# A change to a kernel

A Trainium2 kernel in raw Bass. Each change is traced through the code before it is run; then its result is given, and at the end why.

## The inputs

The reference program's inputs, by name, type and shape:

~~~text
L0_attn_hidden_states: float32 [1, 4096, 256]
L0_attn_position_embeddings: float32 [25, 256]
L0_attn_Wq: float32 [256, 256]
L0_attn_Wk: float32 [256, 256]
L0_attn_Wv: float32 [256, 256]
L0_attn_Wpost: float32 [256, 256]
L0_attn_Wrel: float32 [256, 256]
L0_attn_per_dim_scale: float32 [32]
L0_ffn_norm_weight: float32 [256]
L0_ffn_router_weight: float32 [8, 256]
L0_ffn_gate_up_weight: float32 [8, 1408, 256]
L0_ffn_down_weight: float32 [8, 256, 704]
L0_ffn_residual_alpha: float32 []
~~~

## The kernel

This version passes the check below. Parts that the changes do not touch are left out, as marked.

~~~python
from contextlib import ExitStack
import numpy as np
import concourse.bass as bass
from concourse import mybir
ALU = mybir.AluOpType
ACT = mybir.ActivationFunctionType
F32 = mybir.dt.float32
F32R = mybir.dt.float32r
I32 = mybir.dt.int32
AX_X = mybir.AxisListType.X
P = 128
T, D = 4096, 256
KD = D // P
H, DH = 8, 32
HC = P // DH
CHUNK, PAST = 12, 12
CTX = CHUNK + PAST
NPOS = CTX + 1
SOFTCAP = 50.0
Q_SCALE = DH ** -0.5 / np.log(2.0)
K_SCALE = np.log(1.0 + np.e) / np.log(2.0)
LN_EPS, RMS_EPS = 1e-5, 1e-6
GB = 9
GQ = GB * CHUNK
GK = GQ + PAST
NWIN = 3
NG = -(-(-(-T // CHUNK)) // GB)
LASTT = T - (NG - 1) * GQ
NODD, NEVEN = GB // 2, GB - GB // 2
HK = GK // 2
ORDER = list(range(-1, GB, 2)) + list(range(0, GB, 2))
HV = DH + 1
E, HID = 8, 704
TT = T // P
NB = (2 * T + E * (P - 1)) // P
HALF = HID // 2
HCH = -(-HID // P)
HIDP = HCH * P
GU_COLS = KD * 2 * HID
WC = GU_COLS + HCH * D
NRING = 3
HI, LO = 0, 1
PASSES = ((HI, HI), (HI, LO), (LO, HI))
NPC = 4
PC = WC // NPC
NST = 5
NXG = 5
LPE = 2 * NPC
PCS = 2 * NPC
OOB = 2 * T
ALPHA_LO, ALPHA_HI = -0.5, 2.0
C_ID, C_TRI, C_ONE, C_IOTA = 0, P, 2 * P, 3 * P
C_MASK = 4 * P
C_TOK = C_MASK + GQ
C_OOB = C_TOK + TT
C_BLK = C_OOB + 1
C_EXP = C_BLK + NB
NC = C_EXP + E
def constants():
# ... lines 60 to 66 left out
    before = blk[PAST:][None, :] - blk[:, None]
    c[:GK, C_MASK:C_MASK + GQ] = (before >= 0) & (before <= 1)
    c[:, C_TOK:C_TOK + TT] = P * np.arange(TT)[None, :] + p[:, None] + 1
    c[:, C_OOB] = OOB + 1 + p
    c[:, C_BLK:C_BLK + NB] = P * np.arange(NB)[None, :]
    c[:, C_EXP:C_EXP + E] = np.arange(E)[None, :]
    return c
def program(nc, x, pos_t, wq, wk, wv, wpost, wrel, dim_scale, norm_w, router_t, w_raw, alpha, const_d,
            xn_d, base_d, nrm_d, bd_d, w_split, out):
    with ExitStack() as ctx:
        cursor = [-(-nc.sbuf_base // 32) * 32]
        def sb(name, shape, dt=F32, at=None):
            n = 4 * int(np.prod(shape[1:]))
            if at is None:
                at = cursor[0]
                cursor[0] += -(-n // 32) * 32
            return nc.alloc_sbuf_tensor_at(name, shape, dt, offset=at)
        def sem(name):
            return ctx.enter_context(nc.semaphore(name))
        psum = ctx.enter_context(nc.psum_tensor("psum", [P, 8, 512], F32))
        const = sb("const", [P, NC])
        att_w = sb("att_w", [P, 4, KD, D])
        WQ, WK, WV, WP = range(4)
# ... lines 90 to 101 left out
        iota = const[:, C_IOTA:C_IOTA + P]
        mask = const[0:GK, C_MASK:C_MASK + GQ]
        ring_at = cursor[0]
        w_ring = sb("w_ring", [P, NRING, 2, WC], F32R)
# ... lines 106 to 110 left out
        def tile8(i):
            return spare[:, i, :].rearrange("p (t e) -> p t e", e=E)
        sizes = dict(win=(NWIN + 1) * D, xnT=2 * KD * GK, qT=KD * GQ, qd=3 * H * GQ, kT=3 * KD * GK, bd=2 * H * NPOS,
                     shb=2 * H * CTX, rep=H * GK, unused=776, v1=4 * H * HV, ex=2 * H * GQ, base=3 * D, o=D, oT=KD * GQ,
                     res=2 * D)
        arena_at = cursor[0]
        arena = sb("arena", [P, sum(sizes.values())])
        at, off = {}, 0
        for name, n in sizes.items():
            at[name] = arena[:, off:off + n]
            off += n
        win = at["win"].rearrange("p (b d) -> p b d", b=NWIN + 1)
        base = at["base"].rearrange("p (b d) -> p b d", b=3)
        xnT = at["xnT"].rearrange("p (b k n) -> p b k n", b=2, k=KD)
# ... lines 125 to 136 left out
        def ffn(name, shape, dt=F32):
            at = fcur[0]
            fcur[0] += 4 * int(np.prod(shape[1:]))
            return sb(name, shape, dt, at=at)
        xT = ffn("xT", [P, 2, 2, KD, P], F32R)
        hT = ffn("hT", [P, 2, 2, HCH, P], F32R)
# ... lines 143 to 162 left out
        NOH = 6
# ... lines 164 to 195 left out
        s_tab = sem("s_tab")
        s_rel = sem("s_rel")
        s_qs = sem("s_qs")
        s_ini = sem("s_ini")
        s_win = [sem(f"s_win{i}") for i in range(NWIN + 1)]
        s_xr = [sem(f"s_xr{i}") for i in range(3)]
        s_t = sem("s_t")
        s_te = sem("s_te")
        s_q = sem("s_q")
        s_k = sem("s_k")
        s_v = sem("s_v")
        s_qe = sem("s_qe")
        s_ke = sem("s_ke")
        s_ve = sem("s_ve")
        s_bd = sem("s_bd")
        s_bde = sem("s_bde")
        s_bdw = [sem(f"s_bdw{i}") for i in range(2)]
        s_band = [sem(f"s_band{i}") for i in range(2)]
        s_s = sem("s_s")
        s_th = sem("s_th")
        s_ex = sem("s_ex")
        s_mk = sem("s_mk")
        s_pv = sem("s_pv")
        s_rc = sem("s_rc")
        s_rep = sem("s_rep")
        s_o = sem("s_o")
        s_ot = sem("s_ot")
        s_ote = sem("s_ote")
        s_po = sem("s_po")
        s_r2 = sem("s_r2")
        s_out = [sem(f"s_out{i}") for i in range(2)]
        s_g = [sem(f"s_g{i}") for i in range(NXG)]
        s_xt = sem("s_xt")
        s_xte = sem("s_xte")
        s_xtl = sem("s_xtl")
        s_gt = sem("s_gt")
        s_up = sem("s_up")
        s_sg = sem("s_sg")
        s_h = sem("s_h")
        s_ht = sem("s_ht")
        s_hta = sem("s_hta")
        s_htb = sem("s_htb")
        s_dn = sem("s_dn")
        s_y = sem("s_y")
        s_sc = sem("s_sc")
        s_pad = sem("s_pad")
        TPS = 3
        S_A = -(-TT // TPS) + 1
        S_HOT = S_A + 3
        S_OH = S_HOT + 4
        OPS = 5
        S_TAB = S_OH + -(-2 * TT // OPS)
        XCH = TT // 4
        def window(g):
            return g % NWIN if g < NG - 1 else NWIN
        def query_rows(dram, g):
            t0 = g * GQ
            if g < NG - 1:
                odd = dram[t0:t0 + 2 * NODD * CHUNK, :].rearrange("(i a c) d -> i a c d", a=2, c=CHUNK)[:, 1]
                even = dram[t0 - PAST:t0 + GQ, :] if g else None
                if g:
                    even = even.rearrange("(i a c) d -> i a c d", a=2, c=CHUNK)[:, 1]
                    return [(odd, 0, NODD * CHUNK), (even, NODD * CHUNK, NEVEN * CHUNK)]
            pairs = (min(GQ, T - t0)) // (2 * CHUNK)
            both = dram[t0:t0 + pairs * 2 * CHUNK, :].rearrange("(i a c) d -> i a c d", a=2, c=CHUNK)
            tail = dram[t0 + pairs * 2 * CHUNK:min(t0 + GQ, T), :]
            return [(both[:, 1], 0, pairs * CHUNK), (both[:, 0], NODD * CHUNK, pairs * CHUNK),
                    (tail, (NODD + pairs) * CHUNK, tail.shape[0])]
        def stores(g, b):
            return sum(len(query_rows(out, i)) for i in range(g + 1) if i % 2 == b)
        def piece(n):
            return E - 1 - n // NPC, slice(n % NPC * PC, (n % NPC + 1) * PC)
        NSPL = E * NPC
        XN_PER = 4
        S_SPL = 8
        def xn_tiles(s):
            return range(XCH + XN_PER * s, min(XCH + XN_PER * (s + 1), TT)) if s >= 0 else range(XCH)
        def base_tiles(g):
            return xn_tiles(g + 2) if g >= 0 else range(XCH + 2 * XN_PER)
        def pieces(s):
            def upto(n):
                return min(max(0, (n - S_SPL) * 6 // 5), NSPL)
            return range(upto(s), upto(s + 1))
        def x_bank(b):
            return 7 if b else 2
        block = ctx.enter_context(nc.Block())
        @block.sync
        def _(sp):
            s_done = [0]
            for i in range(HC):
                sp.dma_start(q_scale[DH * i:DH * (i + 1), 1:2], dim_scale).then_inc(s_dim, 16)
            for i in range(4):
                sp.dma_start(x_all[:, i * XCH:(i + 1) * XCH, :],
                             x[i * XCH * P:(i + 1) * XCH * P, :].rearrange("(t p) d -> p t d", p=P)).then_inc(s_x[i], 16)
                if i == 0:
                    sp.dma_start(const[:, :], const_d).then_inc(s_const, 16)
            sp.dma_start(nwb[:, :], norm_w.to_broadcast([P, D])).then_inc(s_small, 16)
            sp.dma_start(al[:, 0:1], alpha.to_broadcast([P, 1])).then_inc(s_small, 16)
            sp.dma_start(rt_w[:, :, :], router_t.rearrange("(k p) e -> p k e", p=P)).then_inc(s_small, 16)
            sp.dma_start(pos_s[:, :, :], pos_t.rearrange("(k p) e -> p k e", p=P)).then_inc(s_small, 16)
            sp.dma_start(wrel_s, wrel.rearrange("(k p) e -> p k e", p=P)).then_inc(s_small, 16)
            for i, w in enumerate((wq, wk, wv, wpost)):
                sp.dma_start(att_w[:, i, :, :], w.rearrange("(k p) e -> p k e", p=P)).then_inc(s_attw, 16)
            def rows4(dram, i):
                return dram[i * XCH * P:(i + 1) * XCH * P, :].rearrange("(t p) d -> p t d", p=P)
            def store_xn(i):
                sp.wait_ge(s_xn, (i + 1) * XCH)
                sp.dma_start(rows4(xn_d, i), xn_all[:, i * XCH:(i + 1) * XCH, :]).then_inc(s_xnst[i], 16)
            def store_base(i):
                sp.wait_ge(s_bs, (i + 1) * XCH)
                sp.dma_start(rows4(base_d, i), base_all[:, i * XCH:(i + 1) * XCH, :]).then_inc(s_bsst[i], 16)
            def rows_stored(done, g):
                for i in range(4):
                    if max(g * GQ - PAST, 0) < (i + 1) * XCH * P and (g + 1) * GQ > i * XCH * P:
                        sp.wait_ge(done[i], 16)
            def store_normed(i):
                sp.wait_ge(s_nrm, (i + 1) * XCH)
                sp.dma_start(nrm_d[i * XCH * P:(i + 1) * XCH * P, :].rearrange("(t p) d -> p t d", p=P),
                             x_all[:, i * XCH:(i + 1) * XCH, :]).then_inc(s_nrmst, 16)
            def load_window(g):
                b = window(g)
                if g >= NWIN and b < NWIN:
                    sp.wait_ge(s_t, g - NWIN + 1)
                rows_stored(s_xnst, g)
                t0 = g * GQ - PAST
                if 0 < g < NG - 1:
                    src = xn_d[t0:t0 + GK, :].rearrange("(i a c) d -> a i c d", a=2, c=CHUNK)
                    for a in range(2):
                        sp.dma_start(win[a * HK:(a + 1) * HK, b, :], src[a]).then_inc(s_win[b], 16)
                    return
                for src, row, n in query_rows(xn_d, g):
                    sp.dma_start(win[PAST + row:PAST + row + n, b, :], src).then_inc(s_win[b], 16)
                if g:
                    sp.dma_start(win[0:PAST, b, :], xn_d[t0:t0 + PAST, :]).then_inc(s_win[b], 16)
            def load_base(g):
                if g >= 3:
                    sp.wait_ge(s_r2, g - 2)
                rows_stored(s_bsst, g)
                for src, row, n in query_rows(base_d, g):
                    sp.dma_start(base[row:row + n, g % 3, :], src).then_inc(s_xr[g % 3], 16)
            def flat_out(g):
                sp.wait_ge(s_bde, g + 1)
                sp.dma_start(bd_d[g], bd[0:GQ, g % 2, :, :].rearrange("q n h -> q (n h)")).then_inc(s_bdw[g % 2], 16)
            def shift_in(g):
                b = g % 2
                sp.wait_ge(s_bdw[b], 16 * (g // 2 + 1))
                if g >= 2:
                    sp.wait_ge(s_rep, g - 1)
                src = bd_d[g].rearrange("(n c) f -> n (c f)", c=CHUNK)[:, 0:CHUNK * CTX * H].rearrange(
                    "n (c f) -> n c f", c=CHUNK)
                r, half = NODD * CHUNK, PAST * H
                dst = shifted[:, b, :, :, :].rearrange("q a n h -> q (a n h)")
                sp.dma_start(dst[0:r, 0:half], src[0:NODD, :, half:2 * half]).then_inc(s_band[b], 16)
                sp.dma_start(dst[0:r, half:2 * half], src[0:NODD, :, 0:half]).then_inc(s_band[b], 16)
                sp.dma_start(dst[r:GQ, :], src[NODD:GB]).then_inc(s_band[b], 16)
            def load_raw(n):
                if n < NSPL:
                    e, cols = piece(n)
                    if n >= NST:
                        sp.wait_ge(s_spl, n - NST + 1)
                    sp.dma_start(stage[:, n % NST, :], w_raw[e, :, cols]).then_inc(s_raw[n % NST], 16)
            def store_split(n):
                e, cols = piece(n)
                if e >= 2:
                    sp.wait_ge(s_spl, n + 1)
                    sp.dma_start(w_split[e, :, :, cols], w_ring[:, e % 2, :, cols].bitcast(F32)).then_inc(s_wst[n % PCS], 16)
            def load_expert(e, i):
                before = (e - 2) * LPE + i
                if before:
                    sp.wait_ge(s_w, 16 * before)
                half, cols = i // NPC, slice(i % NPC * PC, (i % NPC + 1) * PC)
                sp.dma_start(w_ring[:, e % NRING, half, cols].bitcast(F32), w_split[e, :, half, cols]).then_inc(s_w, 16)
# ... lines 368 to 375 left out
            for s in range(NG + 4):
# ... lines 377 to 383 left out
                if 4 <= s:
                    g = s - 4
                    sp.wait_ge(s_r2, g + 1)
                    for dst, row, n in query_rows(out, g):
                        sp.dma_start(dst, res[row:row + n, g % 2, :]).then_inc(s_out[g % 2], 16)
# ... lines 389 to 400 left out
                if s == S_TAB + 1:
                    sp.wait_ge(s_tab, 6)
                    sp.wait_ge(s_nrmst, 16 * 4)
                    for i in range(PCS):
                        sp.wait_ge(s_wst[i], 16 * (NSPL - 2 * NPC) // PCS)
                for i in range(2 * (s - S_TAB - 1), 2 * (s - S_TAB)):
                    if 0 <= i < LPE:
# ... lines 408 to 417 left out
        def _(pool):
            def add_base(t):
                pool.wait_ge(s_xn, t + 1)
                pool.tensor_tensor(base_all[:, t, :], x_all[:, t, :], xn_all[:, t, :], ALU.add).then_inc(s_bs, 1)
            def split(n):
                e, cols = piece(n)
                hi, lo = w_ring[:, e % 2, HI, cols], w_ring[:, e % 2, LO, cols]
                pool.wait_ge(s_hi, n + 1)
                pool.tensor_tensor(lo, stage[:, n % NST, :], hi.bitcast(F32), ALU.subtract).then_inc(s_spl, 1)
            def gather(b):
                if b >= NXG:
                    pool.wait_ge(s_xt, b - NXG + 1)
                pool.indirect_dma_start(
                    out=xg[:, b % NXG, :], out_offset=None, in_=nrm_d,
                    in_offset=bass.IndirectOffsetOnAxis(ap=gat_i[:, b:b + 1], axis=0),
                    bounds_check=T - 1, oob_is_err=False).then_inc(s_g[b % NXG], 16)
            for t in base_tiles(-1):
                add_base(t)
            for g in range(NG):
# ... lines 437 to 442 left out
                pool.wait_ge(s_ex, g + 1)
                pool.tensor_tensor(ex[0:GK, g % 2, :, :], ex[0:GK, g % 2, :, :],
                                   mask.rearrange("p (a n) -> p a n", a=1).to_broadcast([GK, H, GQ]),
                                   ALU.mult).then_inc(s_mk, 1)
                for t in base_tiles(g):
                    add_base(t)
                for n in pieces(g + 2):
                    split(n)
            def scatter(b):
                pool.wait_ge(s_y, b + 1)
                pool.wait_ge(s_sc, 16 * b)
                pool.indirect_dma_start(
                    out=out, out_offset=bass.IndirectOffsetOnAxis(ap=sca_i[:, b:b + 1], axis=0),
                    in_=y[:, b % 2, :], in_offset=None, bounds_check=T - 1, oob_is_err=False,
                    compute_op=ALU.add).then_inc(s_sc, 16)
            for b in range(4, NXG):
                gather(b)
            for i in range(2):
                pool.wait_ge(s_out[i], 16 * stores(NG - 1, i))
            for b in range(NB):
                if b + NXG < NB:
                    gather(b + NXG)
                scatter(b)
            pool.wait_ge(s_sc, 16 * NB)
        @block.scalar
        def _(act):
            act.wait_ge(s_qs, 1)
            act.activation(q_scale[:, 3:4], q_scale[:, 2:3], ACT.Exp, scale=-1.0).then_inc(s_ea, 1)
            act.wait_ge(s_qs, 2)
            act.activation(q_scale[:, 5:6], q_scale[:, 4:5], ACT.Ln).then_inc(s_ea, 1)
            act.wait_ge(s_st, 1)
            act.activation(small[:, 0, :], small[:, 1, :], ACT.Sqrt).then_inc(s_sq, 1)
            act.wait_ge(s_st, 2)
            act.activation(small[:, 3, :], small[:, 4, :], ACT.Sqrt).then_inc(s_sq, 1)
            def normed_evac(t):
                if t < TT:
                    act.wait_ge(s_nt, t + 1)
                    if t >= 2:
                        act.wait_ge(s_lg, t - 1)
                    act.activation(nrmT[:, t % 2, :, :], psum[:, 3, D:2 * D].rearrange("p (k n) -> p k n", k=KD),
                                   ACT.Copy).then_inc(s_nte, 1)
            def round_x(b):
                act.wait_ge(s_xt, b + 1)
                if b >= 2:
                    act.wait_ge(s_up, b - 1)
                loaded = act.value_load(blk_load[0:1, b:b + 1], min_val=16 * LPE, max_val=16 * LPE * (E - 2))
                act.wait_ge(s_w, loaded)
                act.activation(xT[:, b % 2, HI, :, :], psum[:, x_bank(b), 0:D].rearrange("p (k n) -> p k n", k=KD),
                               ACT.Copy).then_inc(s_xte, 1)
            act.wait_ge(s_qs, 3)
            for s in range(-1, NG + 4):
                tile = TPS * (s - 1) if 1 <= s < S_A else TT
                if s == S_A + 1:
                    act.wait_ge(s_ra, 1)
                    act.activation(tile8(2), tile8(1), ACT.Exp).then_inc(s_ea, 1)
                if 0 <= s < NG:
                    act.wait_ge(s_q, s + 1)
                    q_ps = psum[:, 2, D:D + KD * GQ].rearrange("p (k n) -> p k n", k=KD)
                    if s:
                        act.wait_ge(s_bd, s)
                    act.activation(qT[:, :, :], q_ps, ACT.Copy, scale=q_scale[:, 0:1])
                    if s == 0:
                        act.wait_ge(s_ini, 4)
                    if s >= 3:
                        act.wait_ge(s_s, s - 2)
                    for i in range(HC):
                        r = slice(DH * i, DH * (i + 1))
                        ins = act.activation(q_diag[r, s % 3, :, i, :], q_ps[r], ACT.Copy, scale=q_scale[r, 0:1])
                    ins.then_inc(s_qe, 1)
                    act.wait_ge(s_v, s + 1)
                    if s >= 4:
                        act.wait_ge(s_pv, s - 3)
                    act.activation(v1[0:GK, s % 4, :, 0:DH], psum[0:GK, 5, 0:D].rearrange("p (h n) -> p h n", h=H),
                                   ACT.Copy).then_inc(s_ve, 1)
                normed_evac(tile)
                if 0 <= s + 1 < NG:
                    act.wait_ge(s_t, s + 2)
                    if s + 1 >= 2:
                        act.wait_ge(s_v, s)
                    act.activation(xnT[:, (s + 1) % 2, :, :],
                                   psum[:, 2, 0:KD * GK].rearrange("p (k n) -> p k n", k=KD), ACT.Copy).then_inc(s_te, 1)
                normed_evac(tile + 1)
                if 0 <= s - 2 < NG:
                    g = s - 2
                    act.wait_ge(s_s, g + 1)
                    sc = psum[0:GK, 0:2, 0:HC * GQ]
                    act.activation(sc, sc, ACT.Tanh, scale=1.0 / SOFTCAP).then_inc(s_th, 1)
                    act.wait_ge(s_th, g + 1)
                    if g >= 2:
                        act.wait_ge(s_pv, g - 1)
                    act.activation(ex[0:GK, g % 2, :, :].rearrange("p (a h) n -> p a (h n)", a=2), sc, ACT.Exp, scale=SOFTCAP).then_inc(s_ex, 1)
                normed_evac(tile + 2)
                if s == NG:
                    round_x(0)
            for b in range(NB + 1):
                if 0 <= b < NB:
                    act.wait_ge(s_gt, b + 1)
                    if b >= 2:
                        act.wait_ge(s_h, b - 1)
                    act.activation(sg[:, b % 2, :].rearrange("p (a n) -> p a n", a=2), psum[:, 0:2, 0:HALF],
                                   ACT.Silu).then_inc(s_sg, 1)
                if b + 1 < NB:
                    round_x(b + 1)
                if 0 <= b - 1 < NB:
                    act.wait_ge(s_ht, b)
                    if b - 1 >= 2:
                        act.wait_ge(s_dn, b - 2)
                    act.activation(hT[:, (b - 1) % 2, HI, :, :].rearrange("p (a k) n -> p a (k n)", a=2),
                                   psum[:, 4:6, 0:3 * P], ACT.Copy).then_inc(s_hta, 1)
        @block.vector
        def _(dve):
            chain = [0]
            def link(ins):
                chain[0] += 1
                ins.then_inc(s_rt, 1)
                dve.wait_ge(s_rt, chain[0])
            def row(i, shape):
                return small[:, i, :].rearrange("p (t a) -> p t a", a=1).to_broadcast(shape)
            S8 = [P, TT, E]
            dve.memset(v1[:, :, :, DH:HV], 1.0).then_inc(s_ini, 1)
            dve.memset(q_diag[:, :, :, :, :].rearrange("p b k h n -> p (b k h n)"), 0.0).then_inc(s_ini, 1)
            dve.memset(win[:, 0, :], 0.0).then_inc(s_ini, 1)
            dve.memset(win[:, NWIN, :], 0.0).then_inc(s_ini, 1)
            link(dve.memset(rel_bd[:, :, :, :], 0.0))
            dve.wait_ge(s_dim, 16 * HC)
            link(dve.tensor_scalar(q_scale[:, 6:7], q_scale[:, 1:2], -1.0, None, ALU.mult))
            dve.tensor_tensor(q_scale[:, 2:3], q_scale[:, 1:2], q_scale[:, 6:7], ALU.max).then_inc(s_qs, 1)
            dve.wait_ge(s_ea, 1)
            dve.tensor_scalar(q_scale[:, 4:5], q_scale[:, 3:4], 1.0, None, ALU.add).then_inc(s_qs, 1)
            dve.wait_ge(s_ea, 2)
            dve.wait_ge(s_qs, 2)
            link(dve.tensor_scalar(q_scale[:, 6:7], q_scale[:, 4:5], -1.0, None, ALU.add))
            link(dve.tensor_scalar(q_scale[:, 7:8], q_scale[:, 6:7], 0.0, None, ALU.is_equal))
            link(dve.tensor_tensor(q_scale[:, 6:7], q_scale[:, 6:7], q_scale[:, 7:8], ALU.add))
            link(dve.reciprocal(q_scale[:, 6:7], q_scale[:, 6:7]))
            link(dve.scalar_tensor_tensor(out=q_scale[:, 6:7], in0=q_scale[:, 5:6], scalar=q_scale[:, 6:7],
                                          in1=q_scale[:, 7:8], op0=ALU.mult, op1=ALU.add))
            link(dve.tensor_tensor(q_scale[:, 6:7], q_scale[:, 6:7], q_scale[:, 3:4], ALU.mult))
            link(dve.scalar_tensor_tensor(out=q_scale[:, 6:7], in0=q_scale[:, 1:2], scalar=0.0,
                                          in1=q_scale[:, 6:7], op0=ALU.max, op1=ALU.add))
            dve.tensor_scalar(q_scale[:, 0:1], q_scale[:, 6:7], float(Q_SCALE), None, ALU.mult).then_inc(s_qs, 1)
            for t in range(TT):
                if t % XCH == 0:
                    dve.wait_ge(s_x[t // XCH], 16)
                ins = dve.bn_stats(st6[:, t, :], x_all[:, t, :])
            link(ins)
            for t in range(TT):
                ins = dve.bn_aggr(mv[:, t, :], st6[:, t, :])
            link(ins)
            mean, var = mv[:, :, 0], mv[:, :, 1]
            dve.tensor_scalar(small[:, 1, :], var, LN_EPS, None, ALU.add).then_inc(s_st, 1)
            dve.wait_ge(s_sq, 1)
            link(dve.reciprocal(small[:, 2, :], small[:, 0, :]))
            def layernorm(t):
                dve.tensor_scalar(xn_all[:, t, :], x_all[:, t, :], mean[:, t:t + 1], small[:, 2, t:t + 1],
                                  ALU.subtract, ALU.mult).then_inc(s_xn, 1)
            for t in xn_tiles(-1):
                layernorm(t)
            link(dve.tensor_tensor(small[:, 5, :], small[:, 2, :], small[:, 2, :], ALU.mult))
            link(dve.tensor_tensor(small[:, 5, :], small[:, 5, :], var, ALU.mult))
            dve.tensor_scalar(small[:, 4, :], small[:, 5, :], RMS_EPS, None, ALU.add).then_inc(s_st, 1)
# ... lines 604 to 607 left out
            def normed(t):
                dve.wait_ge(s_bs, t + 1)
                dve.tensor_scalar(x_all[:, t, :], x_all[:, t, :], mean[:, t:t + 1], small[:, 6, t:t + 1],
                                  ALU.subtract, ALU.mult).then_inc(s_n1, 1)
                dve.wait_ge(s_n1, t + 1)
                dve.tensor_tensor(x_all[:, t, :], x_all[:, t, :], nwb, ALU.mult).then_inc(s_nrm, 1)
            def round_piece(n):
                e, cols = piece(n)
                if n == 0:
                    for i in range(4):
                        dve.wait_ge(s_xnst[i], 16)
                        dve.wait_ge(s_bsst[i], 16)
                if n >= PCS:
                    dve.wait_ge(s_wst[n % PCS], 16 * (n // PCS))
                dve.wait_ge(s_raw[n % NST], 16 * (n // NST + 1))
                dve.tensor_copy(w_ring[:, e % 2, HI, cols], stage[:, n % NST, :]).then_inc(s_hi, 1)
# ... lines 624 to 628 left out
            def routing():
                dve.wait_ge(s_lg, TT)
                link(dve.tensor_copy(tile8(0), psum[:, 3, 0:TT * E].rearrange("p (t e) -> p t e", e=E)))
                link(dve.tensor_reduce(small[:, 0, :], tile8(0), AX_X, ALU.max))
                dve.tensor_tensor(tile8(1), tile8(0), row(0, S8), ALU.subtract).then_inc(s_ra, 1)
                yield
# ... lines 635 to 639 left out
                def choose(prob, best, hot):
                    link(dve.tensor_reduce(small[:, best, :], prob, AX_X, ALU.max))
                    link(dve.tensor_tensor(tile8(8), prob, row(best, S8), ALU.is_equal))
                    link(dve.scalar_tensor_tensor(out=tile8(9), in0=tile8(8), scalar=-float(E), in1=eidx,
                                                  op0=ALU.mult, op1=ALU.add))
                    link(dve.tensor_reduce(small[:, 7, :], tile8(9), AX_X, ALU.min))
                    link(dve.tensor_scalar(small[:, 7, :], small[:, 7, :], float(E), None, ALU.add))
                    link(dve.tensor_tensor(hot, eidx, row(7, S8), ALU.is_equal))
# ... lines 648 to 653 left out
                yield
                link(dve.tensor_scalar(al[:, 1:2], al[:, 0:1], ALPHA_LO, ALPHA_HI, ALU.max, ALU.min))
                link(dve.tensor_tensor(small[:, 2, :], small[:, 0, :], small[:, 1, :], ALU.add))
                link(dve.reciprocal(small[:, 2, :], small[:, 2, :]))
# ... lines 658 to 666 left out
                yield
                link(dve.tensor_scalar(e8i[:, 0, :], tile8(14)[:, TT - 1, :], float(P - 1), float(P), ALU.add, ALU.max))
                link(dve.tensor_scalar(e8i[:, 1, :], e8i[:, 0, :], 7, 7, ALU.logical_shift_right, ALU.logical_shift_left))
                link(dve.tensor_copy(e8[:, 0, :], e8i[:, 1, :]))
# ... lines 671 to 694 left out
                link(dve.tensor_reduce(bef[:, 0, :], be[:, :, :], AX_X, ALU.add))
                link(dve.tensor_scalar(bef[:, 0, :], bef[:, 0, :], float(E - 1), None, ALU.min))
                link(dve.tensor_scalar(bef[:, 3, :], bef[:, 0, :], -1.0, 1.0, ALU.add, ALU.max))
                dve.tensor_scalar(blk_load[:, :], bef[:, 3, :], 16.0 * LPE, None, ALU.mult).then_inc(s_tab, 1)
                link(dve.tensor_scalar(bef[:, 1, :], bef[:, 0, :], float(NRING), -float(NRING), ALU.is_ge, ALU.mult))
# ... lines 700 to 717 left out
                dve.tensor_copy(slot_w[:, :], psum[:, 3, NB:2 * NB]).then_inc(s_tab, 1)
                link(dve.tensor_scalar(tab[:, 1, :], tab[:, 0, :], -1.0, 0.0, ALU.add, ALU.max))
                dve.tensor_copy(gat_i[:, :], tab[:, 1, :]).then_inc(s_tab, 1)
                link(dve.tensor_scalar(tab[:, 2, :], tab[:, 0, :], 0.0, const[:, C_OOB:C_OOB + 1], ALU.is_equal,
# ... lines 722 to 725 left out
            def rest_x(b):
                dve.wait_ge(s_xte, b + 1)
                dve.tensor_tensor(xT[:, b % 2, LO, :, :], psum[:, x_bank(b), 0:D].rearrange("p (k n) -> p k n", k=KD),
                                  xT[:, b % 2, HI, :, :].bitcast(F32), ALU.subtract).then_inc(s_xtl, 1)
# ... lines 730 to 732 left out
            for s in range(NG + 4):
                for t in range(TPS * s, min(TPS * (s + 1), TT)):
                    normed(t)
                for t in xn_tiles(s):
# ... lines 737 to 751 left out
                if s < NG:
                    dve.wait_ge(s_k, s + 1)
                    if s >= 3:
                        dve.wait_ge(s_s, s - 2)
                    dve.tensor_scalar(kT[:, s % 3, :, :], psum[:, 4, 0:KD * GK].rearrange("p (k n) -> p k n", k=KD),
                                      float(K_SCALE), None, ALU.mult).then_inc(s_ke, 1)
                if 0 <= s - 3 < NG:
# ... lines 759 to 768 left out
                if 0 <= s - 4 < NG:
# ... lines 770 to 774 left out
                        dve.wait_ge(s_out[g % 2], 16 * stores(g - 2, g % 2))
                    dve.tensor_tensor(res[0:GQ, g % 2, :], psum[0:GQ, 7, 0:D], base[0:GQ, g % 3, :],
                                      ALU.add).then_inc(s_r2, 1)
                if s < NG:
                    dve.wait_ge(s_bd, s + 1)
                    if s >= 2:
                        dve.wait_ge(s_bdw[s % 2], 16 * (s // 2))
                    dve.tensor_copy(bd[0:GQ, s % 2, :, :],
                                    psum[0:GQ, 4, D:D + H * NPOS].rearrange("p (h n) -> p n h", h=H)).then_inc(s_bde, 1)
                if 0 <= s - 3 < NG:
                    g = s - 3
                    dve.wait_ge(s_ot, g + 1)
                    if g:
                        dve.wait_ge(s_po, g)
                    dve.tensor_copy(oT[:, :, :], psum[:, 6, 0:KD * GQ].rearrange("p (k n) -> p k n", k=KD)).then_inc(s_ote, 1)
                if s == NG:
                    rest_x(0)
            for i in range(2):
                dve.memset(hb[:, i, HID:HIDP], 0.0).then_inc(s_pad, 1)
            for b in range(NB + 2):
                if b < NB:
                    dve.wait_ge(s_up, b + 1)
                    dve.wait_ge(s_sg, b + 1)
                    if b >= 2:
                        dve.wait_ge(s_ht, b - 1)
                    dve.tensor_tensor(hb[:, b % 2, 0:HID].rearrange("p (a n) -> p a n", a=2), psum[:, 2:4, 0:HALF],
                                      sg[:, b % 2, :].rearrange("p (a n) -> p a n", a=2), ALU.mult).then_inc(s_h, 1)
                if b + 1 < NB:
                    rest_x(b + 1)
                if 0 <= b - 1 < NB:
                    dve.wait_ge(s_hta, b)
                    dve.tensor_tensor(hT[:, (b - 1) % 2, LO, :, :].rearrange("p (a k) n -> p a (k n)", a=2),
                                      psum[:, 4:6, 0:3 * P],
                                      hT[:, (b - 1) % 2, HI, :, :].bitcast(F32).rearrange("p (a k) n -> p a (k n)", a=2),
                                      ALU.subtract).then_inc(s_htb, 1)
                if 0 <= b - 2 < NB:
                    g = b - 2
                    dve.wait_ge(s_dn, g + 1)
                    if g >= 2:
                        dve.wait_ge(s_sc, 16 * (g - 1))
                    dve.tensor_scalar(y[:, g % 2, :], psum[:, 6, 0:D], slot_w[:, g:g + 1], None, ALU.mult).then_inc(s_y, 1)
        @block.tensor
        def _(pe):
            def mm(out_ap, lhs, rhs, first, last):
                return pe.matmul(out_ap, lhs, rhs, start=first, stop=last)
            pe.wait_ge(s_small, 16 * 5)
            pe.wait_ge(s_const, 16)
            for m in range(KD):
                for k in range(KD):
                    ins = mm(psum[:, 6, m * NPOS:(m + 1) * NPOS], wrel_s[:, k, m * P:(m + 1) * P], pos_s[:, k, :],
                             k == 0, k == KD - 1)
            ins.then_inc(s_rel, 1)
            def logits(t):
                if 1 <= t <= TT:
                    u = t - 1
                    pe.wait_ge(s_nte, u + 1)
                    for k in range(KD):
                        ins = mm(psum[:, 3, u * E:(u + 1) * E], nrmT[:, u % 2, k, :], rt_w[:, k, :], k == 0, k == KD - 1)
                    ins.then_inc(s_lg, 1)
                if t < TT:
                    pe.wait_ge(s_nrm, t + 1)
                    for k in range(KD):
                        ins = pe.transpose(psum[:, 3, D + k * P:D + (k + 1) * P], x_all[:, t, k * P:(k + 1) * P], ident)
                    ins.then_inc(s_nt, 1)
            def count():
                pe.wait_ge(s_cnt, 1)
                hot = spare[:, 12, :]
                mm(psum[:, 3, 0:TT * E], tri, hot, True, True).then_inc(s_cnt, 1)
                mm(psum[:, 3, TT * E:2 * TT * E], ones, hot, True, True).then_inc(s_cnt, 1)
            def tables(first, last):
                for n in range(first, min(last, 2 * TT)):
                    pe.wait_ge(s_oh, n + 1)
                    mm(psum[:, 3, 0:2 * NB], oh[:, n % NOH, :], ohb[:, n % NOH, :, :].rearrange("p a n -> p (a n)"),
                       n == 0, n == 2 * TT - 1).then_inc(s_inv, 1)
            def turn(g):
                b = window(g)
                loads = sum(len(query_rows(xn_d, i)) + (i > 0) if i in (0, NG - 1) else 2
                            for i in range(g + 1) if window(i) == b)
                pe.wait_ge(s_win[b], 16 * loads)
                if g:
                    pe.wait_ge(s_qe, g)
                for k in range(KD):
                    ins = pe.transpose(psum[:, 2, k * GK:(k + 1) * GK], win[0:GK, b, k * P:(k + 1) * P],
                                       ident[0:GK, 0:GK])
                ins.then_inc(s_t, 1)
            def turn_x(b):
                pe.wait_ge(s_g[b % NXG], 16 * (b // NXG + 1))
                if b:
                    pe.wait_ge(s_xtl, b)
                for k in range(KD):
                    ins = pe.transpose(psum[:, x_bank(b), k * P:(k + 1) * P], xg[:, b % NXG, k * P:(k + 1) * P], ident)
                ins.then_inc(s_xt, 1)
            slots = [None] * NB
            def gate_up(b):
                slots[b] = pe.value_load(blk_slot[0:1, b:b + 1], min_val=0, max_val=NRING - 1)
                pe.wait_ge(s_xtl, b + 1)
                for j in (0, 1, 2, 3) if b else (2, 3, 0, 1):
                    if b and j == 0:
                        pe.wait_ge(s_sg, b)
                    if b and j == 2:
                        pe.wait_ge(s_h, b)
                    if not b and j == 0:
                        pe.wait_ge(s_ex, NG)
                    for k in range(KD):
                        for px, pw in PASSES:
                            first = (k * 2 * HID) + j * HALF
                            w = w_ring[:, bass.ds(slots[b], 1), pw, first:first + HALF].rearrange("p s n -> p (s n)")
                            ins = mm(psum[:, j, 0:HALF], xT[:, b % 2, px, k, :], w,
                                     k == 0 and (px, pw) == PASSES[0], k == KD - 1 and (px, pw) == PASSES[-1])
                    if b and j == 1:
                        ins.then_inc(s_gt, 1)
                    if not b and j == 3:
                        ins.then_inc(s_up, 1)
                ins.then_inc(s_up if b else s_gt, 1)
            def turn_h(b):
                pe.wait_ge(s_h, b + 1)
                if b:
                    pe.wait_ge(s_hta, b)
                    pe.wait_ge(s_htb, b)
                for c in range(HCH):
                    ins = pe.transpose(psum[:, 4 + c // 3, (c % 3) * P:(c % 3 + 1) * P], hb[:, b % 2, c * P:(c + 1) * P],
                                       ident)
                ins.then_inc(s_ht, 1)
            def down(b):
                pe.wait_ge(s_hta, b + 1)
                pe.wait_ge(s_htb, b + 1)
                if b:
                    pe.wait_ge(s_y, b)
                for c in range(HCH):
                    for ph, pw in PASSES:
                        first = GU_COLS + c * D
                        w = w_ring[:, bass.ds(slots[b], 1), pw, first:first + D].rearrange("p s n -> p (s n)")
                        ins = mm(psum[:, 6, 0:D], hT[:, b % 2, ph, c, :], w,
                                 c == 0 and (ph, pw) == PASSES[0], c == HCH - 1 and (ph, pw) == PASSES[-1])
                ins.then_inc(s_dn, 1)
            def values(g):
                pe.wait_ge(s_mk, g + 1)
                pe.wait_ge(s_ve, g + 1)
                if g:
                    pe.wait_ge(s_ote, g)
                for h in range(H):
                    ins = mm(psum[0:GQ, 6, h * HV:(h + 1) * HV], ex[0:GK, g % 2, h, :], v1[0:GK, g % 4, h, :],
                             True, True)
                ins.then_inc(s_pv, 1)
            def project(g):
                pe.wait_ge(s_ote, g + 1)
                if g:
                    pe.wait_ge(s_r2, g)
                for k in range(KD):
                    ins = mm(psum[0:GQ, 7, 0:D], oT[:, k, :], att_w[:, WP, k, :], k == 0, k == KD - 1)
                ins.then_inc(s_po, 1)
            def scores(g):
                pe.wait_ge(s_rep, g + 1)
                if g:
                    pe.wait_ge(s_ex, g)
                for k in range(KD):
                    for i in range(HC):
                        pe.matmul(psum[0:GK, k, i * GQ:(i + 1) * GQ],
                                  spread[0:GQ, HC * k + i, :, :, :].rearrange("p a r n -> p (a r n)"),
                                  ident[0:GQ, 0:GQ], start=i == 0, stop=False, is_transpose=True)
                    ins = mm(psum[0:GK, k, 0:HC * GQ], kT[:, g % 3, k, :],
                             q_diag[:, g % 3, k, :, :].rearrange("p h n -> p (h n)"), False, True)
                ins.then_inc(s_s, 1)
            def turn_out(g):
                pe.wait_ge(s_o, g + 1)
                for k in range(KD):
                    ins = pe.transpose(psum[:, 6, k * GQ:(k + 1) * GQ],
                                       o_sb[0:GQ, HC * k:HC * (k + 1), :].rearrange("p h n -> p (h n)"),
                                       ident[0:GQ, 0:GQ])
                ins.then_inc(s_ot, 1)
            pe.wait_ge(s_attw, 64)
            pe.wait_ge(s_qs, 3 + KD * HC)
            pe.wait_ge(s_ini, 4)
            turn(0)
            for s in range(NG + 4):
                tile = TPS * (s - 1) if 1 <= s <= S_A else TT + 1
                if s == S_HOT:
                    count()
                if s > S_OH:
                    tables(OPS * (s - S_OH - 1), OPS * (s - S_OH))
                if s < NG:
                    src = xnT[:, s % 2, :, :]
                    pe.wait_ge(s_te, s + 1)
                    if s:
                        pe.wait_ge(s_qe, s)
                    for m in range(KD):
                        for k in range(KD):
                            ins = mm(psum[:, 2, D + m * GQ:D + (m + 1) * GQ], att_w[:, WQ, k, m * P:(m + 1) * P],
                                     src[:, k, PAST:GK], k == 0, k == KD - 1)
                    ins.then_inc(s_q, 1)
                    if s:
                        pe.wait_ge(s_bde, s)
                    for m in range(KD):
                        for k in range(KD):
                            ins = mm(psum[:, 4, m * GK:(m + 1) * GK], att_w[:, WK, k, m * P:(m + 1) * P],
                                     src[:, k, :], k == 0, k == KD - 1)
                    ins.then_inc(s_k, 1)
                    if s:
                        pe.wait_ge(s_ve, s)
                    for k in range(KD):
                        ins = mm(psum[0:GK, 5, 0:D], src[:, k, :], att_w[:, WV, k, :], k == 0, k == KD - 1)
                    ins.then_inc(s_v, 1)
                logits(tile)
                if s + 1 < NG:
                    turn(s + 1)
                if s >= NG and s - 2 < NG:
                    scores(s - 2)
                if s == NG:
                    pe.wait_ge(s_tab, 6)
                    pe.wait_ge(s_nrmst, 16 * 4)
                    pe.wait_ge(s_te, NG)
                    pe.wait_ge(s_qe, NG)
                    turn_x(0)
                if s == NG + 2:
                    pe.wait_ge(s_spl, NSPL)
                    gate_up(0)
                if 0 <= s - 3 < NG:
                    values(s - 3)
                if 0 <= s - 4 < NG:
                    project(s - 4)
                logits(tile + 1)
                if s < NG:
                    pe.wait_ge(s_qe, s + 1)
                    pe.wait_ge(s_ke, s + 1)
                    for k in range(KD):
                        ins = mm(psum[0:GQ, 4, 256 + k * HC * NPOS:256 + (k + 1) * HC * NPOS], qT[:, k, :],
                                 rel_bd[:, k, :, :].rearrange("p h n -> p (h n)"), True, True)
# ... lines 1002 to 1005 left out
                if 0 <= s - 3 < NG:
                    turn_out(s - 3)
            pe.wait_ge(s_r2, NG)
            pe.wait_ge(s_pad, 2)
            for b in range(NB + 2):
# ... lines 1011 to 1018 left out
def weights(gate_up, down):
    w = np.zeros((E, P, WC), gate_up.dtype)
    w[:, :, :GU_COLS] = gate_up.reshape(E, 2 * HID, KD, P).transpose(0, 3, 2, 1).reshape(E, P, GU_COLS)
    dn = np.zeros((E, D, HIDP), down.dtype)
    dn[:, :, :HID] = down
    w[:, :, GU_COLS:] = dn.reshape(E, D, HCH, P).transpose(0, 3, 2, 1).reshape(E, P, HCH * D)
    return w
def kernel(**inputs):
    import concourse.bacc as _bacc
    from concourse.bass_utils import run_bass_kernel_spmd as _run
    def arr(name):
        return np.asarray(inputs[name])
    def turned(a, *axes):
        return np.ascontiguousarray(np.transpose(a, axes))
    arrays = {
        "x": np.ascontiguousarray(arr("L0_attn_hidden_states").reshape(T, D)),
# ... lines 1035 to 1048 left out
    args = [nc.dram_tensor("in_" + n, a.shape, mybir.dt.from_np(a.dtype), kind="ExternalInput").ap() for n, a in arrays.items()]
    args.append(nc.dram_tensor("xn_d", (T, D), F32, kind="Internal").ap())
    args.append(nc.dram_tensor("base_d", (T, D), F32, kind="Internal").ap())
    args.append(nc.dram_tensor("nrm_d", (T, D), F32, kind="Internal").ap())
    args.append(nc.dram_tensor("bd_d", (NG, GQ, NPOS * H), F32, kind="Internal").ap())
    args.append(nc.dram_tensor("w_split", (E, P, 2, WC), F32, kind="Internal").ap())
    args.append(nc.dram_tensor("out", (T, D), F32, kind="ExternalOutput").ap())
    program(nc, *args)
    r = _run(nc, [{"in_" + n: a for n, a in arrays.items()}], core_ids=[0])
    return r.results[0]["out"].reshape(1, T, D)
~~~

## The check

Each version is built for the chip and then run in the instruction-level simulator with its race detector on. The run must end, and the outputs must be finite and agree with the reference within bounds. A version can fail by a data race, a semaphore race, a deadlock, NaN or inf, wrong values, a read of memory that it has not written, or a refusal by the build. The simulator fills memory that was never written with NaN and refuses most reads of bytes that still belong to an earlier tile.

## Change 1, to the kernel above

~~~diff
--- before.py
+++ after.py
@@ -273,9 +273,7 @@
         def base_tiles(g):
             return xn_tiles(g + 2) if g >= 0 else range(XCH + 2 * XN_PER)
         def pieces(s):
-            def upto(n):
-                return min(max(0, (n - S_SPL) * 6 // 5), NSPL)
-            return range(upto(s), upto(s + 1))
+            return range(s - S_SPL, s - S_SPL + 1) if 0 <= s - S_SPL < NSPL else range(0)
         def x_bank(b):
             return 7 if b else 2
         block = ctx.enter_context(nc.Block())
@@ -520,7 +518,7 @@
                     if s + 1 >= 2:
                         act.wait_ge(s_v, s)
                     act.activation(xnT[:, (s + 1) % 2, :, :],
-                                   psum[:, 2, 0:KD * GK].rearrange("p (k n) -> p k n", k=KD), ACT.Copy).then_inc(s_te, 1)
+                                   psum[:, 7, D:D + KD * GK].rearrange("p (k n) -> p k n", k=KD), ACT.Copy).then_inc(s_te, 1)
                 normed_evac(tile + 1)
                 if 0 <= s - 2 < NG:
                     g = s - 2
@@ -852,9 +850,11 @@
                             for i in range(g + 1) if window(i) == b)
                 pe.wait_ge(s_win[b], 16 * loads)
                 if g:
-                    pe.wait_ge(s_qe, g)
+                    pe.wait_ge(s_te, g)
+                if g >= 6:
+                    pe.wait_ge(s_r2, g - 5)
                 for k in range(KD):
-                    ins = pe.transpose(psum[:, 2, k * GK:(k + 1) * GK], win[0:GK, b, k * P:(k + 1) * P],
+                    ins = pe.transpose(psum[:, 7, D + k * GK:D + (k + 1) * GK], win[0:GK, b, k * P:(k + 1) * P],
                                        ident[0:GK, 0:GK])
                 ins.then_inc(s_t, 1)
             def turn_x(b):
@@ -918,6 +918,7 @@
                 ins.then_inc(s_pv, 1)
             def project(g):
                 pe.wait_ge(s_ote, g + 1)
+                pe.wait_ge(s_te, min(g + 6, NG))
                 if g:
                     pe.wait_ge(s_r2, g)
                 for k in range(KD):
~~~

### Trace

**Step 1. Hunks, in order.**
- `pieces(s)`: up to two weight pieces per step become one, for `0 <= s - S_SPL < NSPL`. Touches stage slots, `w_ring`, `s_raw`, `s_hi`, `s_spl`, `s_wst`.
- ACT's `xnT` evacuation reads `psum[:, 7, D:D + KD * GK]` instead of bank 2, columns from 0.
- `turn(g)`: the wait on `s_qe` becomes `s_te >= g`; for `g >= 6` also `s_r2 >= g - 5`.
- The transposes of `turn` write bank 7 from column D.
- `project(g)`: adds `s_te >= min(g + 6, NG)`.

**Step 2. Which pieces run.** NG = ceil(342/9) = 38; NSPL = 8*4 = 32; S_SPL = 8. The new range gives piece 0 at s=8, piece 12 at s=20, piece 23 at s=31 and piece 31 at s=39. Pool calls `pieces(g + 2)` for g = 0..37, so s = 2..39. The last trip gives exactly piece 31, so `s_spl` reaches 32, which PE's `pe.wait_ge(s_spl, NSPL)` needs. Before, the last piece came at s=34. The vector and sync loops run to s=41, but their calls of `pieces` are left out.

**Step 3. Can the later pieces deadlock?** PE waits for `s_spl` 32 at s = NG+2 = 40. Pool's g=37 needs `s_ex` 38; ACT gives that in its trip s=39, from `scores(37)`, which PE issues in trip 39. Then `split(31)` needs `s_hi` 32, from a vector trip around 39. All of this precedes PE's trip 40, so no wait goes back to PE's own later work.

Sync's fixed wait is at S_TAB+1. S_A=12, S_HOT=15, S_OH=19, S_TAB=19+13=32, so s=33. It wants `s_wst[i] >= 16 * 24 / 8 = 48`: three stores in each of eight slots, that is pieces 0..23. Piece 23 now comes at s=31, where it came at s=27. Pool splits it at g=29 after `s_ex` 30, from ACT trip 31. A store call lagging the piece by up to two steps, ahead of this wait in the trip, is issued in time. Its exact lag is left out; this is the thinnest margin in the change.

**Step 4. Slot reuse by pieces.** `round_piece(n)` waits `s_wst[n % PCS] >= 16 * (n // PCS)`. For n=24, that is `s_wst[0]` 48, the store of piece 16; for n=31, piece 23. `load_raw` waits `s_spl >= n - NST + 1`, so stage slot reuse is tied to counts rather than to steps. `split` waits `s_hi, n + 1`. Pieces 24..31 (experts 1 and 0) remain in ring slots 1 and 0. `load_expert(2, i)` writes slot 2, at sync steps 33 to 36, after the `s_wst` wait. These orders hold at the slower pace.

**Step 5. Does the longer life of stage meet an FFN buffer?** `round_x(0)` writes `xT` in ACT trip 38, while pieces 30 and 31 now use stage around steps 38 and 39. The starting value of `fcur` and the placement of stage are left out. `xT` takes 2*2*2*128 = 1024 words, the size of `win`, which is consistent with an arena overlay but does not prove one. Nothing printed puts stage under `xT`; the question remains a small unknown.

**Step 6. Bank 7 space and operands.** GK = 120, so the columns are 256..495 of 512: inside the bank, and disjoint from `project`'s 0..255. TensorE may write PSUM and ScalarE may read it, as before. The bytes are separate, but the Trainium skill's PSUM page guards by bank and quadrant, not by address: even two reads by different engines collide. So ACT's `xnT` read, DVE's `res` read and PE's two writers must exclude each other.

**Step 7. PE transpose against DVE's `res` read.** At PE trip s, `turn(s + 1)` comes before `project(s - 4)`. The newest earlier project is `project(s - 5)`, group g-6 for g = s+1. The wait `s_r2 >= g - 5` covers groups 0..g-6. At s=5, `turn(6)` waits `s_r2` 1, after `project(0)` in trip 4. At s=4, `turn(5)` precedes `project(0)`, so no wait is needed. At s=20, `turn(21)` waits 16, covering `project(15)`. At s=36, `turn(37)` waits 32, covering `project(31)`. Closed at every trip.

**Step 8. Project and the DVE read against ACT's read.** `project(s - 4)` waits `s_te >= s + 2`: ACT has finished with `turn(s + 1)`. At s=4 that is `s_te` 6, for `turn(5)`; at s=36, 38; at s=37 and later `min` gives 38, the total. DVE reads after `s_po`, therefore also after that evacuation. The next ACT read needs the next `turn`, which waits for that `res` read through `s_r2`. ACT and DVE never share the bank. Consecutive turns are separated by `s_te >= g`.

**Step 9. Do the new waits make a cycle?** `project(s - 4)` holds PE for ACT trip s through `xnT(s + 1)`. That needs `s_q`, `s_v` and `s_t` from PE trip s, all issued earlier; `s_bd, s`, `s_s, s - 2` and `s_pv, s - 3` come from trip s-1. `normed_evac(tile)` needs the transpose from `logits(tile)`, before `turn` in trip s; `normed_evac(tile + 1)` comes after the `s_te` increment. `turn(s + 1)` needs `s_r2 >= s - 4`, from DVE trip s-1, fed by `project(s - 5)` in PE trip s-1. The waits lead backwards.

**Step 10. The removed `s_qe` wait.** Bank 2 now holds only q during attention. The q matmul of trip s waits `s_qe, s`; the bd matmul waits `s_qe, s + 1`. `turn_x(0)`, back in bank 2, waits `s_qe, NG`. `xnT` reuse is guarded by ACT's `s_v, s`.

**Step 11. Accumulation and the FFN use of bank 7.** A start in bank 7 clears its written bits. `project`'s two matmuls are consecutive on PE, with the first starting, and no `turn` falls between them. `turn_x(1)` uses bank 7 in the later block loop, after `pe.wait_ge(s_r2, NG)`; the `s_te` 38 wait has also passed. Closed.

**Step 12. Weighing.** No fault is established. The riskiest new access is `turn`'s write to bank 7 beside DVE's `res` read, closed by `pe.wait_ge(s_r2, g - 5)`, with the reverse side closed by `pe.wait_ge(s_te, min(g + 6, NG))`. The remaining doubt is the left-out sync lag behind `s_wst` (a deadlock), then stage's placement (a race). The forecast is a pass.

Verdict before the run: it passes the check (chance of passing: 84 in 100).

### Result

The version passed the check.

## Why change 1 passed

A near version deadlocked:

~~~text
DeadlockException: Deadlock detected!
simulate(): machine quiescent with 22 timeline(s) still parked — deadlock:
  core 0 I-1139: parked on SemWait { wait: SyncWait { sync_type: semaphore, id: 175, ant_name: Some("s_ex"), wait_mode: sem_ge_imm, wait_value: Some(3), wait_reg: None }, receive_overhead_ns: 35 }
  core 0 I-179: parked on SemWait { wait: SyncWait { sync_type: semaphore, id: 168, ant_name: Some("s_bde"), wait_mode: sem_ge_imm, wait_value: Some(5), wait_reg: None }, receive_overhead_ns: 0 }
[cut]
~~~

From that version to this one:

~~~diff
--- before.py
+++ after.py
@@ -852,6 +852,6 @@
                 if g:
                     pe.wait_ge(s_te, g)
-                if g >= 5:
-                    pe.wait_ge(s_r2, g - 4)
+                if g >= 6:
+                    pe.wait_ge(s_r2, g - 5)
                 for k in range(KD):
                     ins = pe.transpose(psum[:, 7, D + k * GK:D + (k + 1) * GK], win[0:GK, b, k * P:(k + 1) * P],
~~~

The weakest place is bank 7, where `turn` now writes beside `project`'s output. In PE trip s the code issues `turn(s + 1)` before `project(s - 4)`, so the newest project already issued is group s-5, which is g-6 for g = s+1. `s_r2 >= g - 5` asks for exactly those groups. `pe.wait_ge(s_te, min(g + 6, NG))` guards the other direction.

The near version asks for one more: at s=4, `turn(5)` waits for `s_r2` 1. Only DVE's add after `project(0)` gives that, and `project(0)` stands later on the same PE queue.

The printed parks fit. ACT's trip 4 waits `s_t, s + 2`, that is 6 from `turn(5)`, before its third Exp; Pool (I-1139, likely its g=2 wait) therefore never sees `s_ex` 3. DVE's fifth bd copy needs PE's later `s_bd` 5; I-179 is likely `flat_out(4)`, parked on `s_bde` 5. The printed part does not show PE's own park, so the `s_r2` wait as root is read from the code.

Deciding rule, from the code: an engine must not wait for a count that needs its own later instruction. The bank x quadrant exclusion comes from a skill page.

On a chip. No chip run of this version is shown, and a pass in the simulator leaves that open.

The trace in hindsight. The forecast was right. Step 7 decided it: it placed `turn(s + 1)` before `project(s - 4)` and matched `g - 5` to the groups already issued, while step 9 led each wait backwards. Step 3's store lag and the vector engine's piece timing rested on left-out lines, as did step 5's stage placement, step 9's `scores` calls and step 11's `turn_x(1)` call. The pass settles the doubts about lag and placement for the simulated run.

To carry over. When a PSUM buffer moves into a bank whose other user is issued on the same engine, work out at each trip which groups that engine has already issued. Where the two share quadrants, the wait together with those already passed must cover all of them for exclusion, and none beyond them for progress.
